# A change to a kernel

A Trainium2 kernel in raw Bass. Each change is traced through the code before it is run; then its result is given, and at the end why.

## The inputs

From the reference program:

~~~python
kernel_name = 'mk_gnn_preln_d4_gnn_r8_c96fd2'
~~~

The reference program's inputs, by name, type and shape:

~~~text
x: float32 [12500, 96]
src: int32 [200000]
dst: int32 [200000]
edge_attr_96: float32 [200000, 96]
L0_gnn_W0: float32 [2, 96, 96]
L0_gnn_b0: float32 [2, 96]
L0_gnn_W1: float32 [2, 96, 96]
L0_gnn_b1: float32 [2, 96]
L0_gnn_W2: float32 [2, 192, 96]
L0_gnn_b2: float32 [2, 96]
L1_gnn_W: float32 [96, 96]
L1_gnn_b: float32 [96]
L2_gnn_W1: float32 [96, 96]
L2_gnn_b1: float32 [96]
L2_gnn_W2: float32 [96, 96]
L2_gnn_b2: float32 [96]
L2_gnn_W3: float32 [96, 96]
L2_gnn_b3: float32 [96]
L3_gnn_Wm1: float32 [192, 96]
L3_gnn_bm1: float32 [96]
L3_gnn_Wm2: float32 [96, 96]
L3_gnn_bm2: float32 [96]
L3_gnn_Wu1: float32 [192, 96]
L3_gnn_bu1: float32 [96]
L3_gnn_Wu2: float32 [96, 96]
L3_gnn_bu2: float32 [96]
~~~

## The kernel

This version passes the check below. Parts that the changes do not touch are left out, as marked.

~~~python
from contextlib import ExitStack
import concourse.bass as bass
from concourse import mybir
F32 = mybir.dt.float32
I32 = mybir.dt.int32
I16 = mybir.dt.int16
BF16 = mybir.dt.bfloat16
FP8 = mybir.dt.float8e4
U8 = mybir.dt.uint8
ALU = mybir.AluOpType
ACT = mybir.ActivationFunctionType
AX = mybir.AxisListType.X
N, D = 12500, 96
E = 200000
NP, NJ = 125, 100
CH = 10
PAIRS = NJ // CH // 2
P = 128
TPG = 8
GE = P * TPG
GROUPS = -(-E // GE)
LAST = E - GE
MASKED = (GROUPS * GE - E) // TPG
WIN = 128
EXTRA = (N - 1) // WIN
DG = GROUPS // 2
DT = DG * TPG
DB = 50
MB, MR = 7, DT // 7
AC = 5
ACW = NJ // AC * WIN
KW = GE + 2 * P
FAR = -1.0e6
# ... lines 34 to 46 stand in the diff
    order, done = [], 0
    for n in range(eights * TPG):
        order.append(("scatter", n))
        upto = -(-(n + 1) * groups // eights)
        order += [("gather", m) for m in range(done, upto)]
        done = upto
    return order
def build(nc, t, out):
    ctx = ExitStack()
    with ctx:
        def sb(name, shape, dt=F32):
            return ctx.enter_context(nc.sbuf_tensor(name, shape, dt))
        def sem(name):
            return ctx.enter_context(nc.semaphore(name))
# ... lines 61 to 73 left out
        AGG = sb("AGG", [D + 1, N + WIN])
# ... lines 75 to 77 left out
        G = sb("G", [P, 2, TPG, D + 1])
        IDX = sb("IDX", [P, 2, TPG], I32)
        QW = sb("QW", [P, 2, D])
        work = sb("work", [P, 11720])
        CW = CH * D
        XC = work[:, 0:CW]
        SQ = work[:, CW:2 * CW]
        H = [work[:, (2 + k) * CW:(3 + k) * CW] for k in range(2)]
        SW = CH * NP
        AGS = [work[0:D + 1, 4 * CW + k * SW:4 * CW + (k + 1) * SW] for k in range(2)]
        HTS = [work[0:D + 1, 4 * CW + (2 + k) * SW:4 * CW + (3 + k) * SW] for k in range(2)]
        QB = G[:, :, :, :].rearrange("p k i f -> p (k i f)")[:, 0:CW]
        R1 = work[:, 8840:9800]
        XL = [work[:, 9800 + k * CW:9800 + (k + 1) * CW] for k in range(2)]
        AB = [work[:, a:a + ACW // 4].bitcast(U8) for a in (2048, 3328, 4608, 8840, 10120)]
        DSB = work[:, 5888:5888 + 3 * D]
        KB = [work[:, 8840 + k * KW:8840 + (k + 1) * KW] for k in range(2)]
        JUNK = work[:, 2048:2048 + 3 * P // 2].bitcast(BF16)
# ... lines 96 to 104 stand in the diff
        XEQ = work[:, 2200:2200 + GROUPS]
        XM = work[:, 2400:2400 + GROUPS]
        XD = work[:, 2600:2600 + 4 * P].rearrange("p (c k) -> p c k", c=4)
        WR = work[:, 4 * CW:4 * CW + 11 * D].rearrange("p (c f) -> p c f", c=11)
        WTR = work[:, 4 * CW + 11 * D:4 * CW + 11 * D + 4 * P].rearrange("p (c k) -> p c k", c=4)
        MS, MD, MF0, MF1, MF2, MF3 = (work[:, 6300 + k * MB * P:6300 + (k + 1) * MB * P] for k in range(6))
        MT = work[:, 2048:2048 + 2 * DT].rearrange("p (c t) -> p c t", c=2)
        IOI = work[:, 3200:3200 + GROUPS + 1].bitcast(I32)
        small = sb("small", [P, 2 * CH * 4])
        st = [small[:, c * 2 * CH:(c + 1) * 2 * CH] for c in range(4)]
        ident = sb("ident", [P, P])
# ... lines 116 to 121 stand in the diff
        rowf = sb("rowf", [1, 4 * GROUPS])
        rowi = sb("rowi", [1, 2 * GROUPS], I32)
        XI = sb("XI", [1, 3 * P], I32)
        NX = sb("NX", [1, 1], I32)
        DEG = sb("DEG", [P, NJ])
        DINV = sb("DINV", [P, NJ])
        RDEG = sb("RDEG", [P, NJ])
        epsc = sb("epsc", [P, 1])
        zcol = sb("zcol", [P, 1])
        mones = sb("mones", [1, P])
        identb = sb("identb", [P, P], BF16)
        KEYC = sb("KEYC", [P, DT])
        ADDR = sb("ADDR", [P, DT], I32)
# ... lines 135 to 154 left out
        PS = ctx.enter_context(nc.psum_tensor("PS", [P, 8, 512], F32))
# ... lines 156 to 175 left out
        n_lo = sem("n_lo")
# ... lines 177 to 190 left out
        s_store = sem("s_store")
        a_idx = sem("a_idx")
        a_rows = [[sem(f"a_rows{s}{k}") for k in range(2)] for s in range(2)]
        a_oh = sem("a_oh")
        a_sum = sem("a_sum")
# ... lines 196 to 205 stand in the diff
        e_msg = sem("e_msg")
        e_idx, e_oh, e_sum, e_acc = (sem(n) for n in ("e_idx", "e_oh", "e_sum", "e_acc"))
        e_rows = [sem(f"e_rows{k}") for k in range(2)]
        f_idx, f_oh, f_sum, f_acc = (sem(n) for n in ("f_idx", "f_oh", "f_sum", "f_acc"))
        f_rows = [sem(f"f_rows{k}") for k in range(2)]
# ... lines 211 to 221 left out
        d_ld = [sem(f"d_ld{m}") for m in range(AC)]
        d_mm = sem("d_mm")
        d_cp = sem("d_cp")
        d_turn = sem("d_turn")
        d_add = sem("d_add")
# ... lines 227 to 235 stand in the diff
        NCH = NJ // CH
        NONE = "the tables are built on the chip from destinations in range"
        def cols(view, j0, n=CH):
            return view[:, 0:N].rearrange("f (p j) -> f j p", j=NJ)[:, bass.ds(j0, n), :]
        def c3(ap):
# ... lines 241 to 245 left out
        def per_block(v):
            return v.rearrange("p (b j) -> p b j", b=2).unsqueeze(3).to_broadcast([NP, 2, 5, D])
# ... lines 248 to 253 left out
        ET = mybir.EngineType
        @block.sync
        def _(sp):
            for name, dst in (("src", SRC[:, :]), ("dst", DSTI)):
# ... lines 258 to 260 left out
                sp.dma_start(dst[:, (GROUPS - 1) * TPG:GROUPS * TPG],
                             t[name][LAST:E].rearrange("(p i) -> p i", i=TPG)).then_inc(s_edges, 16)
            d2 = t["dst"][0:(GROUPS - 1) * GE].rearrange("(a g k) -> a g k", a=1, k=GE)
            sp.dma_start(BASE_I[:, 0:GROUPS - 1], d2[:, :, 0], allow_slow_non_contiguous=True).then_inc(s_rows, 16)
            sp.dma_start(LAST_I[:, 0:GROUPS - 1], d2[:, :, GE - 1], allow_slow_non_contiguous=True).then_inc(s_rows, 16)
            first = (GROUPS - 1) * GE
# ... lines 267 to 270 left out
            for dst, name in ((MS, "src"), (MD, "dst")):
                sp.dma_start(dst[0:MR, :].bitcast(I32).rearrange("r (b e) -> r b e", b=MB),
                             t[name][0:DT * P].rearrange("(b r e) -> r b e", b=MB, e=P)).then_inc(s_m, 16)
            row = lambda ap: ap.rearrange("(a f) -> a f", a=1)
# ... lines 275 to 282 left out
            for dst, src in ((w_l1[0:D], t["L1_gnn_W"]), (w_l1[D:D + 1], row(t["L1_gnn_b"])),
# ... lines 284 to 290 left out
                sp.dma_start(dst, src).then_inc(s_w, 16)
            for k, name in enumerate(("L2_gnn_b1", "L2_gnn_b2", "L2_gnn_b3")):
                sp.dma_start(b_l2[k], row(t[name]).to_broadcast([P, D])).then_inc(s_w, 16)
            stores = [0]
            def node_stores(phase):
                b, m = phase * NCH, 1 + (PHASES[phase] in ("l0b", "l1"))
                with sp.Fori(0, PAIRS) as i:
                    for k in range(2):
                        c = i * 2 + k
                        sp.wait_ge(n_h, c + (b + 1))
                        sp.dma_start(table_rows[:, bass.ds(c * CW, CW)], H[k][0:NP, :]).then_inc(s_store, 16)
                        if m == 2:
                            sp.dma_start(xres[:, bass.ds(c * CW, CW)], XL[k][0:NP, :]).then_inc(s_store, 16)
# ... lines 304 to 311 left out
            sp.dma_start(keys[0, P:P + DT * P].rearrange("(b r e) -> r b e", b=MB, e=P),
                         MF1[0:MR, :].rearrange("r (b e) -> r b e", b=MB)).then_inc(s_key, 16)
# ... lines 314 to 316 left out
            n_extra = load(sp, ET.SP, NX[0:1, 0:1], EXTRA)
            sp.wait_ge(n_lo, 2 + NCH)
# ... lines 319 to 324 left out
            with sp.If(n_extra > 0):
                sp.wait_ge(x_acc, 1 + EXTRA)
# ... lines 327 to 331 left out
            for phase in range(1, 6):
                node_stores(phase)
                b0 = (phase - 1) * DB
                with sp.If(fast > 0):
                    sp.wait_ge(n_lo, 2 + (phase + 1) * NCH)
                    sp.wait_ge(n_tr, 2 + NCH * max(0, phase - 2))
                    sp.wait_ge(s_scat, 16 * DT)
                    with sp.Fori(0, DB) as d:
                        for m in range(AC):
                            sp.wait_ge(d_mm, d * AC + (b0 * AC + m + 1))
# ... lines 342 to 344 left out
            with sp.Fori(0, PAIRS) as i:
                for k in range(2):
                    c = i * 2 + k
                    sp.wait_ge(n_pqc, c + 3)
                    sp.dma_start(table_rows[:, bass.ds(c * CW, CW)], H[k][0:NP, :]).then_inc(s_store, 16)
                    sp.dma_start(q_rows[:, bass.ds(c * CW, CW)], QB[0:NP, :]).then_inc(s_store, 16)
                    sp.dma_start(xres[:, bass.ds(c * CW, CW)], XL[k][0:NP, :]).then_inc(s_store, 16)
                    sp.wait_ge(s_store, c * 48 + (stores[0] + 3) * 16)
                    sp.sem_inc(n_st, 1)
            stores[0] += 3 * NCH
            sp.wait_ge(s_const, 1)
            sp.dma_start(qtable[N:N + WIN, :], QW[:, 1, :]).then_inc(s_x, 16)
            sp.wait_ge(s_x, 16)
            def attributes(row):
                return t["edge_attr_96"][bass.ds(row, GE), :].rearrange("(p i) f -> p (i f)", i=TPG)
            def edge_loads(g, row, k):
                sp.wait_ge(e_sum, g + 1)
# ... lines 362 to 371 stand in the diff
                with sp.Fori(0, EXTRA) as j:
                    sp.wait_ge(x_acc, j + (6 * EXTRA + 1))
                    base = load(sp, ET.SP, XI[0:1, bass.ds(j + P, 1)], N - 1)
                    row = load(sp, ET.SP, XI[0:1, bass.ds(j + 2 * P, 1)], LAST)
                    sp.dma_start(ATTR[0], attributes(row)).then_inc(x_ld, 16)
                    sp.dma_start(QW[:, 0, :], qtable[bass.ds(base, WIN), :]).then_inc(x_ld, 16)
            with sp.Fori(0, PAIRS) as i:
                for k in range(2):
                    c = i * 2 + k
                    sp.wait_ge(n_h, c + (7 * NCH + 1))
                    sp.dma_start(out_rows[:, bass.ds(c * CW, CW)], H[k][0:NP, :]).then_inc(s_store, 16)
# ... lines 383 to 385 left out
        def _(pool):
            pool.memset(QW[:, :, :], 0.0).then_inc(s_const, 1)
            pool.memset(AGG[:, :], 0.0).then_inc(s_const, 1)
            pool.memset(G[:, :, :, D:D + 1], 1.0).then_inc(s_const, 1)
# ... lines 390 to 396 left out
            pool.memset(ident[:, :], 0.0).then_inc(s_const, 1)
# ... lines 398 to 400 left out
            pool.wait_ge(s_dv, SETUP_ADDR)
# ... lines 402 to 404 left out
            n_extra = load(pool, ET.Pool, NX[0:1, 0:1], EXTRA)
            def gather(k, i, done):
                pool.indirect_dma_start(G[:, k, i, 0:D], None, table,
                                        bass.IndirectOffsetOnAxis(ap=IDX[:, k, i:i + 1], axis=0)).then_inc(done, 16)
            def group(k, when, idx, done):
                pool.wait_ge(idx, when)
                pool.nop(nofuse=True)
                for i in range(TPG):
                    gather(k, i, done)
# ... lines 414 to 417 left out
            def first_aggregation():
                pool.wait_ge(n_st, 2 + NCH)
# ... lines 420 to 450 left out
            def aggregation(a):
                pool.wait_ge(n_st, 2 + (a + 1) * NCH)
# ... lines 453 to 462 left out
            def edge_network():
                pool.wait_ge(n_st, 2 + 7 * NCH)
# ... lines 465 to 470 left out
            def node(phase):
# ... lines 472 to 474 left out
                def load_x(c, k):
                    pool.wait_ge(n_st, c + (h0 + 1))
                    pool.nop(nofuse=True)
                    pool.dma_start(XL[k][0:NP, :], src[:, bass.ds(c * CW, CW)]).then_inc(n_xl[k], 16)
                def split(c, k):
# ... lines 480 to 483 left out
                    pool.wait_ge(n_lo, c + (h0 + 2))
# ... lines 485 to 488 left out
                    pool.tensor_tensor(parts[:, :, 2, :], c3(R1), parts[:, :, 1, :], ALU.subtract).then_inc(n_lo, 1)
# ... lines 490 to 502 left out
                load_x(NCH - 1, 1)
                split(NCH - 2, 0)
                split(NCH - 1, 1)
            pool.sem_inc(n_lo, 2)
            node(0)
            first_aggregation()
            pool.wait_ge(s_fast, 1)
            fast = load(pool, ET.Pool, FAST[0:1, 0:1], 1)
            for a in range(1, 6):
                node(a)
                aggregation(a)
            node(6)
            edge_network()
            node(7)
        @block.scalar
        def _(act):
            act.sem_inc(n_ev, 1)
            act.sem_inc(n_rel, 1)
            act.sem_inc(n_hts, 1)
            act.wait_ge(s_const, 11)
            act.wait_ge(s_zmem, 1)
            def clear_block(d):
                act.dma_start(amat_rows[bass.ds(d * P, P), :].rearrange("p (m n) -> p m n", m=AC),
                              ZERO.unsqueeze(1).to_broadcast([P, AC, ACW])).then_inc(s_zero, 16)
            with act.Fori(0, EARLY) as d:
                clear_block(d)
            count = {"xc": 0, "ev": 0, "uns": 0}
            def aggregated(a):
                if a == 0:
                    act.wait_ge(a_acc, 2 + GROUPS)
                    with act.If(n_extra > 0):
                        act.wait_ge(x_acc, 1 + EXTRA)
                else:
# ... lines 536 to 538 left out
                    with act.Else():
                        act.wait_ge(a_acc, 2 + (a + 1) * GROUPS)
                        with act.If(n_extra > 0):
                            act.wait_ge(x_acc, 1 + (a + 1) * EXTRA)
            def node(phase):
# ... lines 544 to 549 left out
                def stage(c, k):
# ... lines 551 to 556 left out
                    if clear:
                        act.wait_ge(n_ags, c + (q0 + 1))
                        act.nop(nofuse=True)
                        act.activation(cols(AGG[0:D], c * CH), zcol[0:D, 0:1].unsqueeze(2).to_broadcast([D, CH, NP]),
                                       ACT.Copy).then_inc(n_cleared, 1)
                    if unsplit:
                        stage_input(c + (uns0 + 1), k)
                def step(c, k):
# ... lines 565 to 578 left out
                    act.activation(parts[:, :, 0, :], c3(H[k]), ACT.Copy).then_inc(n_hi, 1)
                    if turn:
                        act.wait_ge(n_tr, c + (ev0 + 3))
                        if name == "l2c":
                            hs = HTS[k][0:D, :].rearrange("f (j p) -> f j p", j=CH)
                            act.wait_ge(n_pqc, c + 1)
                            dst = [hs[:, 0:4, :], hs[:, 4:8, :], hs[:, 8:10, :]]
                        else:
                            dst = [cols(AGG[0:D], c * CH + b, n) for b, n in ((0, 4), (4, 4), (8, 2))]
# ... lines 588 to 592 left out
                def second_part(c):
# ... lines 594 to 598 left out
                    act.activation(parts[:, :, 1, :], c3(R1), ACT.Copy).then_inc(n_mid, 1)
# ... lines 600 to 618 left out
            def index(g, k, when, used, done, first=0):
                act.wait_ge(used, when)
                act.nop(nofuse=True)
                act.activation(IDX[:, k, :], SRC[:, bass.ds(g * TPG + first * TPG, TPG)], ACT.Copy).then_inc(done, 1)
            def first_indices():
# ... lines 624 to 629 left out
                def fill(s, k, landed):
# ... lines 631 to 635 left out
                    act.activation(SVALF[:, k, :], MULT[:, bass.ds(s * TPG, TPG)], ACT.Copy).then_inc(s_val, 1)
                    act.wait_ge(s_val, s + 1)
                    act.nop(nofuse=True)
                    act.activation(SVAL[:, k, :].bitcast(FP8), SVALF[:, k, :], ACT.Copy, saturate=False).then_inc(s_fill, 1)
# ... lines 640 to 657 left out
            def beside_dense(a):
                g0, b0 = (a - 1) * DG, (a - 1) * DB
                def copy_sums(d):
                    act.wait_ge(d_mm, d * AC + (b0 + 2) * AC)
                    act.activation(DSB, PS[:, 2, 0:3 * D], ACT.Copy).then_inc(d_cp, 1)
                for k in range(2):
                    index(k, k, g0 + k + 1, f_sum, f_idx, first=DG)
                with act.Fori(0, DG // 2 - 1) as i:
                    copy_sums(i)
                    for k in range(2):
                        index(i * 2 + (k + 2), k, i * 2 + (g0 + k + 3), f_sum, f_idx, first=DG)
                copy_sums(DG // 2 - 1)
                copy_sums(DG // 2)
# ... lines 671 to 696 stand in the diff
                        act.wait_ge(a_sum, 2 + (a + 1) * GROUPS)
                    else:
                        act.wait_ge(e_sum, 2 + GROUPS)
                    with act.Fori(0, EXTRA) as j:
                        act.wait_ge(x_acc, j + (a * EXTRA + 1))
                        g = load(act, ET.Activation, XI[0:1, bass.ds(j, 1)], GROUPS - 1)
                        act.nop(nofuse=True)
# ... lines 704 to 710 stand in the diff
            first_indices()
            extras(0)
            act.wait_ge(s_dv, DEGREES)
            act.activation(DINV[0:NP, :], DEG[0:NP, :], ACT.Sqrt).then_inc(s_rt, 1)
            act.wait_ge(s_fast, 1)
            fast = load(act, ET.Activation, FAST[0:1, 0:1], 1)
            for a in range(1, 6):
                aggregated(a - 1)
                node(a)
                with act.If(fast > 0):
# ... lines 721 to 729 left out
            with act.Fori(0, PAIRS) as i:
                for k in range(2):
                    c = i * 2 + k
                    act.wait_ge(n_out, c + (6 * NCH + 1))
# ... lines 734 to 740 left out
        def _(dve):
            dve.sem_inc(n_read, 2)
            dve.sem_inc(a_acc, 2)
            dve.memset(work[:, 5408:5408 + ACW // 4], 0.0).then_inc(s_zmem, 1)
            dve.sem_inc(x_acc, 1)
# ... lines 746 to 749 left out
            def link(ins):
                steps[0] += 1
                ins.then_inc(s_dv, 1)
                dve.wait_ge(s_dv, steps[0])
# ... lines 754 to 763 left out
            link(dve.tensor_tensor_scan(C_ROW, ones[0:1, 0:1].to_broadcast([1, GROUPS]), NE_ROW, 0.0,
                                        ALU.mult, ALU.add))
            link(dve.tensor_tensor(CX_ROW, C_ROW, NE_ROW, ALU.subtract))
            link(dve.tensor_copy(NX[0:1, 0:1], C_ROW[:, GROUPS - 1:GROUPS]))
            assert steps[0] == SETUP_ROWS
            dve.wait_ge(s_pe, 1)
            link(dve.tensor_copy(XTAB[:, 0:2, :], PS[:, 0, 0:2 * GROUPS].rearrange("p (c g) -> p c g", c=2)))
            link(dve.tensor_copy(XTAB[:, 2, :], PS[:, 1, 0:GROUPS]))
# ... lines 772 to 777 stand in the diff
            link(dve.tensor_scalar(XEQ, XTAB[:, 0, :], PCOL[:, 0:1], None, ALU.is_le))
            link(dve.reduce_sum(gj, XEQ, AX))
            link(dve.tensor_scalar(XEQ, IOF[:, :], gj, None, ALU.is_equal))
            link(dve.tensor_tensor(XM, XEQ, XTAB[:, 1, :], ALU.mult))
            link(dve.reduce_sum(cx, XM, AX))
            link(dve.tensor_tensor(XM, XEQ, XTAB[:, 2, :], ALU.mult))
            link(dve.reduce_sum(gb, XM, AX))
            link(dve.tensor_tensor(used, PCOL[:, 0:1], XTAB[:, 0, GROUPS - 1:GROUPS], ALU.is_lt))
            link(dve.tensor_tensor(shift, PCOL[:, 0:1], cx, ALU.subtract))
            link(dve.tensor_scalar(shift, shift, 1.0, float(WIN), ALU.add, ALU.mult))
            link(dve.tensor_scalar(four[0], gj, float(GROUPS - 1), None, ALU.min))
            link(dve.tensor_tensor(gb, gb, shift, ALU.add))
            link(dve.tensor_tensor(four[1], gb, used, ALU.mult))
# ... lines 791 to 808 left out
            ms, md, f0, f1, f2, f3 = (v[0:MR, :] for v in (MS, MD, MF0, MF1, MF2, MF3))
            ms, md = ms.bitcast(I32), md.bitcast(I32)
            stt = dve.scalar_tensor_tensor
# ... lines 812 to 834 left out
            for c, dst in enumerate((KEYC[:, :], MT[:, 0, :], MT[:, 1, :])):
                dve.wait_ge(s_pe, 5 + c)
                for b, (b0, b1) in enumerate(((0, 4), (4, MB))):
                    link(dve.tensor_copy(dst[:, b0 * MR:b1 * MR], PS[:, 2 * c + b, 0:(b1 - b0) * MR]))
            link(dve.tensor_scalar(MT[:, 1, :], MT[:, 1, :], float(P * NJ * WIN), None, ALU.mult))
            link(dve.tensor_copy(MT[:, 0, :].bitcast(I32), MT[:, 0, :]))
            link(dve.tensor_copy(MT[:, 1, :].bitcast(I32), MT[:, 1, :]))
            assert steps[0] == SETUP_ADDR
            gap, top, none, ok, mdeg = (okrow[:, k:k + 1] for k in range(5))
            link(dve.tensor_tensor(NE_ROW[:, 0:DG], BASE_F[:, 1:DG + 1], BASE_F[:, 0:DG], ALU.subtract))
            link(dve.reduce_max(gap, NE_ROW[:, 0:DG], AX))
            link(dve.tensor_scalar(gap, gap, 512.0, None, ALU.is_le))
            link(dve.tensor_scalar(top, BASE_F[:, DG:DG + 1], float(DB * WIN), None, ALU.is_lt))
# ... lines 848 to 853 stand in the diff
                link(dve.memset(HTS[k][D:D + 1, :], 1.0))
            dve.sem_inc(s_ready, 1)
            assert steps[0] == SETUP_DONE
            count = {"chain": 0, "xc": 0, "tr": 0, "xl": 0}
            def node(phase):
                name = PHASES[phase] if phase < 7 else "fin"
                ch0, xc0, tr0 = count["chain"], count["xc"], count["tr"]
                q0, h0 = (phase - 1) * NCH, phase * NCH
# ... lines 862 to 866 left out
                def chunk(i, k):
# ... lines 868 to 873 left out
                    def stats(src, view):
# ... lines 875 to 882 left out
                        if view == 4:
                            dve.tensor_tensor(c4(XC), src, per_block(mean), ALU.add).then_inc(n_xc, 1)
                        else:
                            dve.tensor_tensor(c3(XC), src, per_block3(mean), ALU.add).then_inc(n_xc, 1)
                        dve.wait_ge(n_sq, v)
                        dve.reduce_sum(st[1][0:NP, 0:CH], c3(SQ), AX).then_inc(n_var, 1)
                        dve.wait_ge(n_sd, v)
                        then(dve.reciprocal(st[3][0:NP, 0:CH], st[2][0:NP, 0:CH]))
                    def h_free():
                        dve.wait_ge(n_st, c + (h0 + 1))
                        dve.wait_ge(n_tr, c + (tr0 + 1) if turn else tr0 + 2)
                        dve.wait_ge(n_lo, c + (h0 + 1) if name != "fin" else h0 + 2)
# ... lines 895 to 902 left out
                    if name == "l0a":
                        stats(prod, 4)
                        h_free()
                        dve.tensor_tensor(c4(H[k]), prod, per_block(inv), ALU.mult).then_inc(n_h, 1)
                        dve.wait_ge(n_h, c + (h0 + 1))
                        dve.sem_inc(n_read, 1)
                    elif name == "fin":
                        h_free()
                        dve.tensor_tensor(c4(H[k]), xk.rearrange("p (b j f) -> p b j f", b=2, f=D), prod,
                                          ALU.add).then_inc(n_h, 1)
                        dve.wait_ge(n_h, c + (h0 + 1))
                        dve.sem_inc(n_read, 1)
                    else:
                        if name == "l0b":
                            stats(prod, 4)
                            dve.tensor_tensor(c4(XC), prod, per_block(inv), ALU.mult).then_inc(n_read, 1)
                        elif name == "l1":
                            dve.tensor_tensor(c4(XC), prod, per_block(RDEG[0:NP, bass.ds(c * CH, CH)]),
                                              ALU.mult).then_inc(n_read, 1)
                        elif name != "in":
                            dve.tensor_tensor(c4(XC), prod, per_block(dinv), ALU.mult).then_inc(n_read, 1)
# ... lines 924 to 939 left out
                        dve.scalar_tensor_tensor(out=c3(H[k]), in0=c3(XC), scalar=0.0, in1=per_block3(scale),
                                                 op0=ALU.max, op1=ALU.mult).then_inc(n_h, 1)
                        dve.wait_ge(n_h, c + (h0 + 1))
                        if name == "l2c":
                            dve.wait_ge(n_pq, c + 1)
                            dve.wait_ge(n_st, c + (h0 + 2))
                            dve.wait_ge(n_lo, c + (h0 + 3))
# ... lines 947 to 949 left out
                with dve.Fori(0, PAIRS) as i:
# ... lines 951 to 953 left out
                count["chain"] += chain_n * NCH
                count["xc"] += stats_n * NCH
                count["tr"] += turn * NCH
            def one_hot(dst, rel):
                return dve.tensor_tensor(dst, IOF[:, 0:WIN].unsqueeze(1).to_broadcast([P, TPG, WIN]),
                                         rel.unsqueeze(2).to_broadcast([P, TPG, WIN]), ALU.is_equal)
# ... lines 960 to 974 stand in the diff
                                      ALU.mult).then_inc(done, 1)
            def ready(a):
                dve.wait_ge(n_st, 2 + (a + 1) * NCH)
                dve.wait_ge(n_lo, 2 + (a + 1) * NCH)
                dve.wait_ge(n_tr, 2 + count["tr"])
                dve.wait_ge(n_ev, 1 + count["tr"])
                if a:
                    dve.wait_ge(n_cleared, {1: 1, 2: 2, 6: 3}.get(a, 2) * NCH)
            def make(g, k, when, used, done, first=0):
                dve.wait_ge(used, when)
                one_hot(OH[k], REL[:, bass.ds(g * TPG + first * TPG, TPG)]).then_inc(done, 1)
            def add(g, k, v, sums, accs, rows, net=False, first=0, dense=None):
                base = load(dve, ET.DVE, BASE_I[0:1, bass.ds(g + first, 1)], N - 1)
                dve.wait_ge(sums, v + 3)
                dve.wait_ge(accs, v + 2)
                if dense is not None:
                    dve.wait_ge(d_add, dense)
                accumulate(rows, base, EWIN if net else PS[0:rows, k, 0:WIN]).then_inc(accs, 1)
            def extras(a, rows, net=False):
                with dve.If(n_extra > 0):
                    with dve.Fori(0, EXTRA) as j:
                        v = j + (a * EXTRA + 1)
                        g = load(dve, ET.DVE, XI[0:1, bass.ds(j, 1)], GROUPS - 1)
                        base = load(dve, ET.DVE, XI[0:1, bass.ds(j + P, 1)], N - 1)
                        dve.wait_ge(x_acc, v)
                        dve.tensor_scalar(XREL[:, :], REL[:, bass.ds(g * TPG, TPG)], SHIFT[:, bass.ds(j, 1)], None,
                                          ALU.subtract).then_inc(x_sub, 1)
# ... lines 1002 to 1009 stand in the diff
                        accumulate(rows, base, EWIN if net else PS[0:rows, 0, 0:WIN]).then_inc(x_acc, 1)
                    dve.wait_ge(x_acc, (a + 1) * EXTRA + 1)
            def first_aggregation():
                def values(i, k):
                    dve.wait_ge(s_kb[k], i * 16 + 16)
                    for n in range(TPG):
                        tile = i * (2 * TPG) + (k * TPG + n)
                        dve.wait_ge(s_cnt, tile + 2 * TPG)
                        dve.tensor_scalar(JUNK, KB[k][:, n * P:(n + 3) * P], KEYC[:, bass.ds(tile, 1)], None,
                                          ALU.is_equal, ALU.add, accum_out=MULT[:, bass.ds(tile, 1)]).then_inc(s_cnt, 1)
                ready(0)
                make(0, 0, 1, a_sum, a_oh)
                with dve.Fori(0, DG // 2) as i:
# ... lines 1023 to 1036 left out
            def aggregation(a):
                ready(a)
                with dve.If(fast > 0):
                    g0, b0 = (a - 1) * DG, (a - 1) * DB
                    def add_block(d, v):
# ... lines 1042 to 1045 left out
                        dve.tensor_tensor(block_cols, block_cols, PS[0:D, 3, 0:WIN], ALU.add).then_inc(d_add, 1)
                    def pair(i, last=False):
# ... lines 1048 to 1059 left out
                    pair(DG // 2 - 1, last=True)
                    add_block(DB - 1, g0 + DG)
                with dve.Else():
                    g0 = a * GROUPS
                    make(0, 0, g0 + 1, a_sum, a_oh)
                    with dve.Fori(0, GROUPS // 2 - 1) as i:
                        for k in range(2):
                            g = i * 2 + k
                            make(g + 1, 1 - k, g + (g0 + 2), a_sum, a_oh)
                            add(g, k, g + g0, a_sum, a_acc, D)
                    make(GROUPS - 1, 1, g0 + GROUPS, a_sum, a_oh)
                    add(GROUPS - 2, 0, g0 + GROUPS - 2, a_sum, a_acc, D)
# ... lines 1072 to 1096 stand in the diff
                extras(6, D, net=True)
            node(0)
            n_extra = load(dve, ET.DVE, NX[0:1, 0:1], EXTRA)
            first_aggregation()
# ... lines 1101 to 1106 stand in the diff
            assert steps[0] == DEGREES
            dve.wait_ge(s_rt, 1)
            link(dve.reciprocal(DINV[0:NP, :], DINV[0:NP, :]))
            dve.wait_ge(s_pe, 8)
            link(dve.reduce_max(mdeg, PS[0:1, 7, 0:P], AX))
            link(dve.tensor_scalar(mdeg, mdeg, MULT_MAX, None, ALU.is_le))
            link(dve.tensor_tensor(ok, ok, mdeg, ALU.mult))
# ... lines 1114 to 1120 left out
                aggregation(a)
            node(6)
            edge_network()
            node(7)
        @block.tensor
# ... lines 1126 to 1132 stand in the diff
            pe.matmul(PS[:, 0, 0:2 * GROUPS], ones[0:1, :], rowf[:, 0:2 * GROUPS], start=True, stop=True)
            pe.matmul(PS[:, 1, 0:GROUPS], ones[0:1, :], BASE_F, start=True, stop=True).then_inc(s_pe, 1)
            pe.wait_ge(s_dv, SETUP_EXTRA)
            pe.matmul(PS[:, 2, :], ones[:, :], XD, start=True, stop=True).then_inc(s_pe, 1)
            pe.wait_ge(s_w, 16 * 32)
            for m in range(4):
                last = pe.transpose(PS[0:D, 3, m * P:m * P + D + 1], WR[0:D + 1, m, :], ident[0:D + 1, 0:D + 1])
# ... lines 1140 to 1152 left out
            n_extra = load(pe, ET.PE, NX[0:1, 0:1], EXTRA)
            count = {"tr": 0, "uns": 0}
            def node(phase):
# ... lines 1156 to 1199 left out
                def turned(c, k):
                    pe.wait_ge(n_h, c + (h0 + 1))
                    pe.wait_ge(n_ev, c + (tr0 + 1))
                    if name == "l2c":
                        pe.wait_ge(n_pqc, c + 2)
                    for j in range(CH):
                        last = pe.transpose(PS[0:D, 4 + j // 4, (j % 4) * NP:(j % 4 + 1) * NP],
                                            H[k][0:NP, j * D:(j + 1) * D], ident[0:NP, 0:NP])
                    last.then_inc(n_tr, 1)
                    if name == "l2c":
                        pe.wait_ge(n_ev, c + (tr0 + 2))
                        for half, b0 in ((0, 2 * k), (1, 4)):
                            for j in range(CH):
                                last = pe.matmul(PS[0:NP, b0 + j // 5, (j % 5) * D:(j % 5 + 1) * D],
                                                 HTS[k][0:D, j * NP:(j + 1) * NP],
                                                 w_m1[:, half * D:(half + 1) * D], start=True, stop=True)
                        last.then_inc(n_pq, 1)
                if name == "fin":
                    pe.wait_ge(e_acc, 2 + GROUPS)
                    with pe.If(n_extra > 0):
                        pe.wait_ge(x_acc, 1 + 7 * EXTRA)
# ... lines 1221 to 1224 left out
                else:
# ... lines 1226 to 1230 left out
                    product(NCH - 1, 1)
                    turned(NCH - 2, 0)
                    turned(NCH - 1, 1)
                count["tr"] += turn * NCH
                count["uns"] += NCH * (name in ("l0a", "l0b", "fin"))
            def window_sums(k, rows, done):
                for i in range(TPG):
                    last = pe.matmul(PS[0:rows, k, 0:WIN], G[:, k, i, 0:rows], OH[k][:, i, :],
                                     start=(i == 0), stop=(i == TPG - 1))
                last.then_inc(done, 1)
            def turn_one_hots(k, done):
                for i in range(TPG):
# ... lines 1243 to 1262 stand in the diff
                    for i in range(4 * b, 4 * b + 4):
                        last = pe.matmul(PS[:, OUT_B[b], (i % 4) * D:(i % 4 + 1) * D], RT[:, i * P:(i + 1) * P],
                                         w_m2, start=True, stop=True)
                    last.then_inc(done, 1)
            def message_sums(k, v, msg, done):
                for i in range(TPG):
                    if i % 4 == 0:
                        pe.wait_ge(msg, v + (i // 4 + 1))
                    last = pe.matmul(EWIN, MSG[:, i, :], OH[k][:, i, :], start=(i == 0), stop=(i == TPG - 1))
                last.then_inc(done, 1)
            def group(k, v, landed, rows_sem, oh, sums, accs, rows):
                pe.wait_ge(oh, v + 1)
                pe.wait_ge(rows_sem, landed)
                pe.wait_ge(accs, v + 1)
                window_sums(k, rows, sums)
            def all_groups(a, rows):
# ... lines 1279 to 1282 left out
                with pe.If(n_extra > 0):
                    pe.wait_ge(a_acc, 2 + (a + 1) * GROUPS)
                    with pe.Fori(0, EXTRA) as j:
                        pe.wait_ge(x_oh, j + (a * EXTRA + 1))
                        pe.wait_ge(x_rows[a // 4], j * (16 * TPG) + (a % 4 * EXTRA + 1) * 16 * TPG)
                        window_sums(0, rows, x_sum)
            def with_dense(a):
# ... lines 1290 to 1293 left out
                def dense(d, pieces, later=True):
                    for m in pieces:
# ... lines 1296 to 1304 left out
                        last.then_inc(d_mm, 1)
                def turn_sums(d):
                    pe.wait_ge(d_cp, d + (b0 + 1))
                    pe.wait_ge(d_add, d + (b0 + 1))
                    for m in range(3):
                        last = pe.matmul(PS[0:D, 3, 0:WIN], DSB[:, m * D:(m + 1) * D], ident[:, :],
                                         start=(m == 0), stop=(m == 2))
                    last.then_inc(d_turn, 1)
                pe.wait_ge(n_lo, 2 + (a + 1) * NCH)
                pe.wait_ge(n_read, 2 + a * NCH)
                dense(0, range(AC), later=False)
                with pe.Fori(0, DG // 2) as i:
                    gathered(i, 0)
                    turn_sums(i)
                    dense(i + 1, range(3))
                    gathered(i, 1)
# ... lines 1321 to 1348 stand in the diff
                        pe.wait_ge(x_oh, j + (6 * EXTRA + 1))
# ... lines 1350 to 1357 stand in the diff
            pe.wait_ge(s_dv, DEGREES)
            pe.transpose(PS[0:1, 7, 0:P], col[:, 5:6], ident[:, :]).then_inc(s_pe, 1)
            pe.wait_ge(s_fast, 1)
            fast = load(pe, ET.PE, FAST[0:1, 0:1], 1)
            for a in range(1, 6):
                node(a)
                with pe.If(fast > 0):
# ... lines 1365 to 1390 left out
~~~

## The check

Each version is built for the chip and then run in the instruction-level simulator with its race detector on. The run must end, and the outputs must be finite and agree with the reference within bounds. A version can fail by a data race, a semaphore race, a deadlock, NaN or inf, wrong values, a read of memory that it has not written, or a refusal by the build. The simulator fills memory that was never written with NaN and refuses most reads of bytes that still belong to an earlier tile. The race detector takes semaphore waits and drains, with what follows from them, as order. Queue order serves between TensorE's matmuls and transposes, except in the row-tile case below; on another engine it does not order a compute instruction's write after an earlier compute instruction's read, whatever the distance. It also counts as data races, when nothing orders them, two engines on one PSUM bank and 32-partition quadrant, reads included; two matmuls from different row tiles of one tiling mode into one bank and quadrant; and two Pool instructions in which different Q7 cores both read or both write the same 16 partitions, the cores being counted from each operand's start partition. A wait on an engine's compute instruction covers its earlier compute instructions. Most reads of SBUF or PSUM bytes last written under another tensor's name are refused, padding included.

## Change 1, to the kernel above

~~~diff
--- before.py
+++ after.py
@@ -34,13 +34,13 @@
 EPS = 1e-5
 MULT_MAX = 16.0
 SETUP_ROWS = 10
-SETUP_EXTRA = SETUP_ROWS + 4 + 16 + 4
+SETUP_EXTRA = SETUP_ROWS + 5 + 16 + 4
 SETUP_TURNED = SETUP_EXTRA + 3
 SETUP_KEYS = SETUP_TURNED + 6 + 1 + 4
 SETUP_PLACES = SETUP_KEYS + 16
 SETUP_ADDR = SETUP_PLACES + 9
-SETUP_DONE = SETUP_ADDR + 7 + 2
-DEGREES = SETUP_DONE + 4
+SETUP_DONE = SETUP_ADDR + 7 + 2 + 3
+DEGREES = SETUP_DONE + 5
 EARLY, PLAIN = 12, 26
 MG, ME, MIXED = 14, 8, 12
 def mixed_order(groups, eights):
@@ -96,9 +96,9 @@
         ZERO = work[:, 5408:5408 + ACW // 4].bitcast(U8)
         OH = [work[:, k * TPG * WIN:(k + 1) * TPG * WIN].rearrange("p (i w) -> p i w", i=TPG) for k in range(2)]
         ATTR = [work[:, 2048 + k * TPG * D:2048 + (k + 1) * TPG * D] for k in range(2)]
-        OHT = work[:, 3584:3584 + GE]
-        MSG = work[:, 4608:4608 + TPG * D].rearrange("p (i f) -> p i f", i=TPG)
-        PRE = work[:, 5376:5376 + TPG * D].rearrange("p (i f) -> p i f", i=TPG)
+        OHT = [work[:, 3584 + k * GE:3584 + (k + 1) * GE] for k in range(2)]
+        DROW = [work[:, 8840 + k * GE:8840 + (k + 1) * GE].bitcast(I32) for k in range(2)]
+        MSG = work[:, 10888:10888 + TPG * D].rearrange("p (i f) -> p i f", i=TPG)
         RT = work[0:D + 1, 4 * CW + 2 * SW:4 * CW + 2 * SW + GE]
         DSTI = work[:, 0:GROUPS * TPG].bitcast(I32)
         XTAB = work[:, 1600:1600 + 3 * GROUPS].rearrange("p (c g) -> p c g", c=3)
@@ -116,6 +116,7 @@
         ones = sb("ones", [P, P])
         IOF = sb("IOF", [P, GROUPS])
         PCOL = sb("PCOL", [P, 1])
+        PLACE = sb("PLACE", [P, GROUPS])
         SHIFT = sb("SHIFT", [P, P])
         XREL = sb("XREL", [P, TPG])
         col = sb("col", [P, 12])
@@ -196,10 +197,8 @@
         a_acc = sem("a_acc")
         e_attr = [sem(f"e_attr{k}") for k in range(2)]
         e_q = [sem(f"e_q{k}") for k in range(2)]
-        e_turn = sem("e_turn")
+        e_dst = [sem(f"e_dst{k}") for k in range(2)]
         e_oht = sem("e_oht")
-        e_q2e = sem("e_q2e")
-        e_add = sem("e_add")
         e_pre = sem("e_pre")
         e_rel = sem("e_rel")
         e_out = sem("e_out")
@@ -227,9 +226,9 @@
         x_rows = [sem("x_rows0"), sem("x_rows1")]
         x_idx, x_sub, x_oh, x_sum, x_acc = (
             sem(n) for n in ("x_idx", "x_sub", "x_oh", "x_sum", "x_acc"))
-        x_ld, x_turn, x_oht, x_q2e, x_add, x_pre, x_rel, x_out, x_msg = (
-            sem(n) for n in ("x_ld", "x_turn", "x_oht", "x_q2e", "x_add", "x_pre", "x_rel", "x_out", "x_msg"))
-        TURN_B, Q_B, PRE_B, OUT_B = (0, 4), (2, 3), (5, 6), (1, 7)
+        x_ld, x_turn, x_oht, x_pre, x_rel, x_out, x_msg = (
+            sem(n) for n in ("x_ld", "x_turn", "x_oht", "x_pre", "x_rel", "x_out", "x_msg"))
+        TURN_B, PRE_B, OUT_B = (0, 4), ((5, 6), (2, 3)), (1, 7)
         EWIN = PS[0:D, OUT_B[0], 4 * D:4 * D + WIN]
         HE = GE // 2
         PHASES = ["in", "l0a", "l0b", "l1", "l2a", "l2b", "l2c"]
@@ -362,10 +361,23 @@
                 base = load(sp, ET.SP, BASE_I[0:1, bass.ds(g, 1)], N - 1)
                 sp.dma_start(ATTR[k], attributes(row)).then_inc(e_attr[k], 16)
                 sp.dma_start(QW[:, k, :], qtable[bass.ds(base, WIN), :]).then_inc(e_q[k], 16)
-            with sp.Fori(0, GROUPS // 2 - 1) as i:
+            def destinations(g, row, k):
+                if g is not None:
+                    sp.wait_ge(e_oht, g - 1)
+                sp.dma_start(DROW[k], t["dst"][bass.ds(row, GE)].rearrange("(a e) -> a e", a=1).to_broadcast([P, GE])
+                             ).then_inc(e_dst[k], 16)
+            sp.wait_ge(n_lo, 2 + 7 * NCH)
+            destinations(None, 0, 0)
+            for g in range(2):
+                edge_loads(g, g * GE, g)
+                destinations(None if g == 0 else 2, (g + 1) * GE, 1 - g)
+            with sp.Fori(1, GROUPS // 2 - 1) as i:
                 for k in range(2):
-                    edge_loads(i * 2 + k, (i * 2 + k) * GE, k)
+                    g = i * 2 + k
+                    edge_loads(g, g * GE, k)
+                    destinations(g + 1, (g + 1) * GE, 1 - k)
             edge_loads(GROUPS - 2, (GROUPS - 2) * GE, 0)
+            destinations(GROUPS - 1, LAST, 1)
             edge_loads(GROUPS - 1, LAST, 1)
             with sp.If(n_extra > 0):
                 sp.wait_ge(e_acc, 2 + GROUPS)
@@ -671,26 +683,25 @@
             def copy_turned(when, turned, done):
                 act.wait_ge(turned, when)
                 for b in range(2):
-                    last = act.activation(OHT[:, b * HE:(b + 1) * HE], PS[:, TURN_B[b], :], ACT.Copy)
+                    last = act.activation(OHT[0][:, b * HE:(b + 1) * HE], PS[:, TURN_B[b], :], ACT.Copy)
                 last.then_inc(done, 1)
-            def relu(v, pre, done):
+            def relu(v, k, pre, done):
                 for b in range(2):
                     act.wait_ge(pre, v + (b + 1))
-                    act.activation(RT[0:D, b * HE:(b + 1) * HE], PS[0:D, PRE_B[b], :], ACT.Relu,
+                    act.activation(RT[0:D, b * HE:(b + 1) * HE], PS[0:D, PRE_B[k][b], :], ACT.Relu,
                                    bias=bcols[:, 0:1]).then_inc(done, 1)
             def edge_network():
                 index(0, 0, 2, e_sum, e_idx)
                 index(1, 1, 2, e_sum, e_idx)
-                copy_turned(1, e_turn, e_oht)
                 with act.Fori(0, GROUPS // 2 - 1) as i:
                     for k in range(2):
                         g = i * 2 + k
-                        relu(g * 2, e_pre, e_rel)
-                        index(g + 2, k, g * 2 + 2, e_add, e_idx)
-                        copy_turned(g + 2, e_turn, e_oht)
-                relu(GROUPS * 2 - 4, e_pre, e_rel)
-                copy_turned(GROUPS, e_turn, e_oht)
-                relu(GROUPS * 2 - 2, e_pre, e_rel)
+                        index(g + 2, k, g * 2 + 2, e_pre, e_idx)
+                        act.wait_ge(e_out, g * 2 + 2)
+                        relu(g * 2, k, e_pre, e_rel)
+                for g in (GROUPS - 2, GROUPS - 1):
+                    act.wait_ge(e_out, g * 2 + 2)
+                    relu(g * 2, g % 2, e_pre, e_rel)
             def extras(a):
                 with act.If(n_extra > 0):
                     if a < 6:
@@ -704,7 +715,7 @@
                         act.activation(IDX[:, 0, :], SRC[:, bass.ds(g * TPG, TPG)], ACT.Copy).then_inc(x_idx, 1)
                         if a == 6:
                             copy_turned(j + 1, x_turn, x_oht)
-                            relu(j * 2, x_pre, x_rel)
+                            relu(j * 2, 0, x_pre, x_rel)
             node(0)
             act.wait_ge(s_ready, 1)
             n_extra = load(act, ET.Activation, NX[0:1, 0:1], EXTRA)
@@ -772,6 +783,7 @@
             link(dve.tensor_tensor(REL[:, :].rearrange("p (g i) -> p g i", i=TPG),
                                    REL[:, :].rearrange("p (g i) -> p g i", i=TPG),
                                    XTAB[:, 2, :].unsqueeze(2).to_broadcast([P, GROUPS, TPG]), ALU.subtract))
+            link(dve.tensor_scalar(PLACE[:, :], XTAB[:, 2, :], PCOL[:, 0:1], None, ALU.add))
             link(dve.memset(REL[0:MASKED, (GROUPS - 1) * TPG:GROUPS * TPG], FAR))
             gj, cx, gb, used, shift = (col[:, k:k + 1] for k in range(5))
             four = [col[:, 8 + k:9 + k] for k in range(4)]
@@ -848,6 +860,10 @@
             link(dve.tensor_scalar(none, C_ROW[:, GROUPS - 1:GROUPS], 0.0, None, ALU.is_equal))
             link(dve.tensor_tensor(ok, gap, top, ALU.mult))
             link(dve.tensor_tensor(ok, ok, none, ALU.mult))
+            ends = md.rearrange("r (b e) -> r b e", e=P)
+            link(dve.memset(col[:, 6:7], 0.0))
+            link(dve.tensor_tensor(f3[:, 0:MB], ends[:, :, 0], ends[:, :, P - 1], ALU.is_equal))
+            link(dve.reduce_max(col[0:MR, 6:7], f3[:, 0:MB], AX))
             dve.wait_ge(s_addr, 1)
             dve.wait_ge(s_key, 48)
             for k in range(2):
@@ -960,15 +976,9 @@
             def accumulate(rows, base, sums):
                 window = AGG[0:rows, bass.ds(base, WIN)]
                 return dve.tensor_tensor(window, window, sums, ALU.add)
-            def hidden_sum(k, v, q2e, done):
+            def messages(k, v, outs, done, first=0):
                 for b in range(2):
-                    dve.wait_ge(q2e, v + (b + 1))
-                    dve.tensor_tensor(PRE[:, 4 * b:4 * b + 4, :],
-                                      PS[:, Q_B[b], 0:4 * D].rearrange("p (i f) -> p i f", f=D),
-                                      G[:, k, 4 * b:4 * b + 4, 0:D], ALU.add).then_inc(done, 1)
-            def messages(k, v, outs, done):
-                for b in range(2):
-                    dve.wait_ge(outs, v + (b + 1))
+                    dve.wait_ge(outs, v + (b + 1 + first))
                     dve.tensor_tensor(MSG[:, 4 * b:4 * b + 4, :],
                                       PS[:, OUT_B[b], 0:4 * D].rearrange("p (i f) -> p i f", f=D),
                                       ATTR[k][:, 4 * b * D:4 * (b + 1) * D].rearrange("p (i f) -> p i f", f=D),
@@ -1002,8 +1012,6 @@
                         dve.wait_ge(x_sub, v)
                         one_hot(OH[0], XREL[:, :]).then_inc(x_oh, 1)
                         if net:
-                            dve.wait_ge(x_rows[1], j * (16 * TPG) + (2 * EXTRA + 1) * 16 * TPG)
-                            hidden_sum(0, j * 2, x_q2e, x_add)
                             dve.wait_ge(x_ld, j * 32 + 32)
                             messages(0, j * 2, x_out, x_msg)
                         dve.wait_ge(x_sum, v)
@@ -1072,25 +1080,27 @@
                     add(GROUPS - 1, 1, g0 + GROUPS - 1, a_sum, a_acc, D)
                     extras(a, D)
             def edge_network():
-                def hidden(g, k, pair):
-                    dve.wait_ge(e_rows[k], pair * (16 * TPG) + 16 * TPG)
-                    hidden_sum(k, g * 2, e_q2e, e_add)
+                def turned(g, k, pair):
+                    dve.wait_ge(e_dst[k], pair * 16 + 16)
+                    dve.wait_ge(e_pre, g * 2)
+                    dve.tensor_scalar(OHT[k].rearrange("w (i p) -> w i p", i=TPG),
+                                      DROW[k].rearrange("w (p i) -> w i p", i=TPG), PLACE[:, bass.ds(g, 1)], None,
+                                      ALU.is_equal).then_inc(e_oht, 1)
                 def message(g, k, pair):
                     dve.wait_ge(e_attr[k], pair * 16 + 16)
-                    messages(k, g * 2, e_out, e_msg)
+                    messages(k, g * 2, e_out, e_msg, 2)
                 ready(6)
-                make(0, 0, 1, e_sum, e_oh)
-                make(1, 1, 2, e_sum, e_oh)
-                hidden(0, 0, 0)
+                for k in range(2):
+                    turned(k, k, 0)
+                    make(k, k, k + 1, e_sum, e_oh)
                 with dve.Fori(0, GROUPS // 2 - 1) as i:
                     for k in range(2):
                         g = i * 2 + k
+                        turned(g + 2, k, i + 1)
                         message(g, k, i)
-                        hidden(g + 1, 1 - k, i + k)
                         add(g, k, g, e_sum, e_acc, D, net=True)
                         make(g + 2, k, g + 3, e_sum, e_oh)
                 message(GROUPS - 2, 0, GROUPS // 2 - 1)
-                hidden(GROUPS - 1, 1, GROUPS // 2 - 1)
                 add(GROUPS - 2, 0, GROUPS - 2, e_sum, e_acc, D, net=True)
                 message(GROUPS - 1, 1, GROUPS // 2 - 1)
                 add(GROUPS - 1, 1, GROUPS - 1, e_sum, e_acc, D, net=True)
@@ -1101,6 +1111,7 @@
             dve.wait_ge(s_degl, 16)
             dve.wait_ge(s_cnt, DT + 2 * TPG)
             link(dve.reduce_max(col[:, 5:6], MULT[:, :], AX))
+            link(stt(out=col[:, 5:6], in0=col[:, 6:7], scalar=2.0 * MULT_MAX, in1=col[:, 5:6], op0=ALU.mult, op1=ALU.max))
             link(dve.tensor_scalar(RDEG[0:NP, :], DEG[0:NP, :], 1.0, None, ALU.max))
             link(dve.reciprocal(RDEG[0:NP, :], RDEG[0:NP, :]))
             link(dve.tensor_scalar(DEG[0:NP, :], DEG[0:NP, :], 1.0, None, ALU.add))
@@ -1126,7 +1137,7 @@
         def _(pe):
             pe.sem_inc(n_out, 2)
             pe.sem_inc(n_tr, 2)
-            for s, v in ((a_sum, 2), (e_sum, 2), (f_sum, 2), (d_mm, AC)):
+            for s, v in ((a_sum, 2), (e_sum, 2), (f_sum, 2), (e_out, 2), (d_mm, AC)):
                 pe.sem_inc(s, v)
             pe.wait_ge(s_const, 11)
             pe.wait_ge(s_dv, SETUP_ROWS)
@@ -1243,20 +1254,14 @@
                     last = pe.transpose(PS[:, TURN_B[i // 4], (i % 4) * P:(i % 4 + 1) * P], OH[k][:, i, :],
                                         ident[:, :])
                 last.then_inc(done, 1)
-            def q_to_edges(k, done):
-                for i in range(TPG):
-                    last = pe.matmul(PS[:, Q_B[i // 4], (i % 4) * D:(i % 4 + 1) * D], OHT[:, i * P:(i + 1) * P],
-                                     QW[:, k, :], start=True, stop=True)
-                    if i % 4 == 3:
-                        last.then_inc(done, 1)
-            def turn_hidden(v, added, done):
-                for i in range(TPG):
-                    if i % 4 == 0:
-                        pe.wait_ge(added, v + (i // 4 + 1))
-                    last = pe.transpose(PS[0:D, PRE_B[i // 4], (i % 4) * P:(i % 4 + 1) * P], PRE[:, i, :],
-                                        ident[:, :])
-                    if i % 4 == 3:
-                        last.then_inc(done, 1)
+            def hidden(k, done):
+                for b in range(2):
+                    bank = PRE_B[k][b]
+                    pe.matmul(PS[0:D, bank, :], QW[:, k, :], OHT[k][:, b * HE:(b + 1) * HE], start=True, stop=False)
+                    for i in range(4):
+                        last = pe.matmul(PS[0:D, bank, i * P:(i + 1) * P], G[:, k, 4 * b + i, 0:D], ident[:, :],
+                                         start=False, stop=(i == 3))
+                    last.then_inc(done, 1)
             def edge_out(v, rel, done):
                 for b in range(2):
                     pe.wait_ge(rel, v + (b + 1))
@@ -1321,28 +1326,24 @@
                     dense(i + 1, range(3, AC))
                 turn_sums(DB - 1)
             def edge_network():
-                def q_part(g, k, pair):
+                def hidden_layer(g, k, pair):
                     pe.wait_ge(e_oht, g + 1)
                     pe.wait_ge(e_q[k], pair * 16 + 16)
-                    q_to_edges(k, e_q2e)
-                def group(g, k, pair, last=False):
-                    turn_hidden(g * 2, e_add, e_pre)
-                    if not last:
-                        pe.wait_ge(e_oh, g + 2)
-                        turn_one_hots(1 - k, e_turn)
+                    pe.wait_ge(e_rows[k], pair * (16 * TPG) + 16 * TPG)
+                    hidden(k, e_pre)
+                def rest(g, k):
                     pe.wait_ge(e_acc, g + 2)
                     edge_out(g * 2, e_rel, e_out)
-                    if not last:
-                        q_part(g + 1, 1 - k, pair + k)
+                    pe.wait_ge(e_oh, g + 1)
                     message_sums(k, g * 2, e_msg, e_sum)
-                pe.wait_ge(e_oh, 1)
-                turn_one_hots(0, e_turn)
-                q_part(0, 0, 0)
+                hidden_layer(0, 0, 0)
                 with pe.Fori(0, GROUPS // 2 - 1) as i:
                     for k in range(2):
-                        group(i * 2 + k, k, i)
-                group(GROUPS - 2, 0, GROUPS // 2 - 1)
-                group(GROUPS - 1, 1, GROUPS // 2 - 1, last=True)
+                        hidden_layer(i * 2 + k + 1, 1 - k, i + k)
+                        rest(i * 2 + k, k)
+                hidden_layer(GROUPS - 1, 1, GROUPS // 2 - 1)
+                rest(GROUPS - 2, 0)
+                rest(GROUPS - 1, 1)
                 with pe.If(n_extra > 0):
                     pe.wait_ge(e_acc, 2 + GROUPS)
                     with pe.Fori(0, EXTRA) as j:
@@ -1350,8 +1351,8 @@
                         turn_one_hots(0, x_turn)
                         pe.wait_ge(x_oht, j + 1)
                         pe.wait_ge(x_ld, j * 32 + 32)
-                        q_to_edges(0, x_q2e)
-                        turn_hidden(j * 2, x_add, x_pre)
+                        pe.wait_ge(x_rows[1], j * (16 * TPG) + (2 * EXTRA + 1) * 16 * TPG)
+                        hidden(0, x_pre)
                         edge_out(j * 2, x_rel, x_out)
                         message_sums(0, j * 2, x_msg, x_sum)
             all_groups(0, D + 1)
~~~

### Trace

1. Hunks in order.
- Constants: `SETUP_EXTRA` +1, `SETUP_DONE` +3, `DEGREES` +1 more.
- `work` map: `OHT` doubled (3584..5632), `DROW` at 8840..10888, `MSG` moved to 10888..11656, `PRE` gone.
- `PLACE` [P,196] added.
- Semaphores: `e_turn`, `e_q2e`, `e_add` out, `e_dst[2]` in; `x_q2e`, `x_add` out. Banks: `Q_B` gone, `PRE_B` is ((5,6),(2,3)).
- SP: `destinations` loads. ACT: `relu` takes k, new `e_out` waits, `index` waits `e_pre`.
- DVE: `PLACE`, the `ends` test through `f3` and `col[:,6]`, `turned`, `message` with `first=2`, one `stt` before `DEGREES`.
- PE: `e_out` starts at 2, `hidden` accumulates Q and P parts, loop reordered. Extras follow.

2. Counts. `PLACE` is one link (5). `ends` adds memset, tensor_tensor, reduce_max: 3. After `SETUP_DONE` the links are reduce_max, stt, max, reciprocal, add: 5. The asserts agree.

3. Space. `MSG` ends at 10888+768=11656, below 11720. `PLACE` adds 784 bytes per partition: small growth.

4. Algebra. `OHT` column i*P+p is edge p*8+i, as `"w (p i) -> w i p"` gives. `hidden` computes QW^T·OHT, 96x512, one full bank with `start=True`, then adds G^T over 128-column pieces with `start=False`. The bits of the bank are set by the first matmul, so all four add. Masked edges of group 195 may match `PLACE`, but their `OH` rows are zero through `FAR`. The int32 `DROW` compares exactly in fp32, since values are below 12500.

5. `DROW` reuse. GROUPS is 196. g=0 loads DROW[0], then DROW[1]; destinations(2) waits `e_oht` 1, so turned(0) is done; destinations(3) waits 2. The Fori runs i=1..96, reaching destinations(194), then 195 with LAST. Each `e_dst[k]` load is issued after the earlier one was waited for, so no increments mix. Closed by `sp.wait_ge(e_oht, g - 1)`.

6. Does the loop lock up? turned(1) waits `e_pre` 2, which is hidden(0), needing only `e_oht` 1, `e_q[0]` and the rows. In trip g, turned(g+2) waits 2g+4, i.e. hidden(g+1), which PE issues before rest(g) and which needs turned(g+1). SP edge_loads(g+1) needs `e_sum` g+2, i.e. sum g-1, done before DVE's add(g-1). ACT relu(g) waits `e_out` 2g+2, i.e. edge_out(g-1) with the start of 2. Last: turned(195) waits 390, hidden(194), issued in the trip for g=193. No cycle.

7. WAR inside the loop. RT: `act.wait_ge(e_out, g * 2 + 2)`. PRE banks: hidden(g+2) follows rest(g), which waited `e_rel` 2g+2. Banks 1 and 7: `pe.wait_ge(e_acc, g + 2)` means add(g-1) is done. messages waits 2g+3 and 2g+4, right with start 2. `G` and `IDX`: index(g+2) waits hidden(g). `MSG`: add(g-1) waited for sum g-1. `OH`: `e_sum` g+3. ATTR and QW: `e_sum` g+1. All ordered.

8. Entry to the edge phase. `DROW` lies over R1 (8840..9800) and XL (9800..11720). SP waits `n_lo` 2+7*NCH, so the splits that read R1 are done; XL stores were waited for by `s_store`. AGS and H under `OHT` are covered by `ready(6)`. Entry is sound.

9. Exit from the edge phase. What writes XL next? Pool `node(7)`: `pool.wait_ge(n_st, c + (h0 + 1))` is 71 and 72 for c=0,1; `n_st` is already 72 before the edge network (Pool's own `n_st, 2 + 7 * NCH`). Pool's last gather group needs `e_idx` for 195, which ACT gives after `e_pre` 388, hidden(193). turned(195) reads DROW[1] (9864..10888) only after `e_pre` 390, and messages 194 and 195 write `MSG` (10888..11656) later still. An XL load at 9800..11720 issued after the last gathers is not ordered with either by any printed wait. Before the change nothing in the edge phase used 8840..11720 (MSG was 4608..5376, PRE 5376..6144), so no wait was needed there. The Pool lines 465-470 and 490-502 are left out, so a wait there, for example on a node-7 result, cannot be excluded.

10. Does the `wait_ge(n_st)` help? It counts stores of earlier chunks, not `e_acc` or `e_msg`; PE's `e_acc` 2+GROUPS wait in "fin" holds PE, not Pool. The question stays open toward a race: the Pool DMA write against DVE's DROW read and MSG write, and PE's MSG read.

11. Setup: `f3[:, 0:MB]` is written at 10780..10787 of partitions 0..111. MF3 starts at 6300+5*896=10780, inside XL[1] (10760..11720). The write comes after `SETUP_ADDR`, while Pool's printed wait is `s_dv, SETUP_ADDR`, after which it goes on to `node(0)`. If node 0 loads XL there and no left-out wait comes first, its DMA meets the new DVE write unordered. DVE's `s_key` and `s_addr` waits stand after the new write. Lines 402-404 and the start of `n_st` are left out. `md` (7196..8092) is read before the HTS memsets on DVE itself. `ends` only lowers `ok`, which selects the slow path and stays correct.

12. Extras: `copy_turned` writes OHT[0] after `e_acc` is complete; `hidden(0, x_pre)` waits `x_rows[1]` and `x_ld`; PRE_B[0] is used by both sides; `messages` uses `first=0` with `x_out` starting at 0. Consistent.

13. Weighing. The arithmetic, counts and loop protocol hold. Two reuses of the XL columns lack a printed ordering: f3 at setup and DROW/MSG against Pool's node-7 prefetch. The setup one would be met first; the node-7 one has the wider overlap. Both would be data races. Hidden Pool waits could close them, so the forecast is a data race with moderate confidence.

Verdict before the run: it fails with a data race (chance of passing: 42 in 100).

### Result

The version failed with a data race.

~~~text
RaceCondition: Single-core race (core 0)
WRITE(work) without proper synchronization with prior op READ(work) which is DVE instruction #3978, but this WRITE is only synchronized with DVE instructions through #3975. The current op is SDMA packets on SWDGE queue 0 (qPoolDynamic) engines 0,1,2,3,4,5,6,7,8,9,10,11,12,13,14,15 (#7880 on engine 0).
Prior Instruction I-8705 : DVE TensorScalarPtr out=[dt.float32@work_set+3584:[[11720, 128], [1, 1024]]] in=[dt.int32@work_set+8840:[[11720, 128], [1, 8], [8, 128]], dt.float32@PLACE_set:R[DVE_tmp_8708][[196, 128], [1, 1]]] op0=AluOpType.is_equal reverse0=False op1=AluOpType.bypass reverse1=False apply_transpose=False is_tensor_scalar_addr=False is_scalar_tensor_tensor=False is_tensor_tensor_scan=False negate_second_output=False  update:S[e_oht]++1
Current Instruction I-3651 :  PL DMACopy out=[dt.float32@work_set+9800:[[11720, 125], [1, 960]]] in=[dt.float32@xres_set:[[9600, 125], [1, 960]]] queue=qPoolDynamic mode=Copy oob_is_err=True cce_op=AluOpType.bypass single_packet=False ant_dge_precooked=False  update:S[n_xl0]+=16
~~~

## Trying a fix

Step 9 found this. The SWDGE write at 9800 (`n_xl0`) is `XL[0]`; DVE #3978 is `turned(194)` reading `DROW[0]`, 8840..9864. Coverage stops at #3975, `messages` 191. Before `node(7)` Pool needs all groups finished, and `MSG`'s extras too; waiting there covers both `XL` buffers.

~~~diff
--- before.py
+++ after.py
@@ -526,4 +526,7 @@
             node(6)
             edge_network()
+            pool.wait_ge(e_acc, 2 + GROUPS)
+            with pool.If(n_extra > 0):
+                pool.wait_ge(x_acc, 1 + 7 * EXTRA)
             node(7)
         @block.scalar
~~~

The last `add` follows every `turned` and `messages` on DVE and waits for PE's last sum, so `e_acc` at 2 + GROUPS covers the `DROW` reads and the `MSG` writes and reads. `x_acc` at 1 + 7 * EXTRA does so for extras. PE's "fin" uses the same counts. Pool has issued its edge gathers by then, so no cycle appears. A hidden second race in left-out node lines is the main risk. Chance of passing: 86 in 100.

The patched version passed the check.

The pass bears out that Pool's new waits close the reported race on `DROW`; it ran in the simulator, not on a chip. That the load of `XL[1]` was unordered with `MSG` as well is read from the code, with lines of Pool's `node` left out; no message reports it. The messages do not show whether a run took the `x_acc` branch. The patch cures the fault and keeps the whole change. It gives up the overlap of node 7's XL loads with the last groups. XL[0] meets only `DROW`, so its load need not wait for `MSG`; the patch holds back both loads.

## Why change 1 failed

The check's rule decides: only semaphore waits and drains, with what follows from them, order a write after an earlier read on another engine. In the passing kernel `OHT`, `MSG` and `PRE` lay below column 6144, clear of XL, so Pool needed no such wait. The change put `DROW` and `MSG` on the columns of `XL` and gave Pool none: `index(195)`, which releases the last gathers, and turned(194) both wait for `e_pre` at 388, and neither waits for the other.

On a chip the load could overwrite destinations that `turned` has yet to read: the Trainium skill, under "Trainium Architecture — The Big Picture", calls unsynchronised concurrent access to one memory a real hazard. No version was run on a chip.

The trace in hindsight. The forecast of a data race was right, and step 9 decided it. It named turned(195) on `DROW[1]`; the reported pair is turned(194) on `DROW[0]`, over columns 9800 to 9864.

Step 13 is false in part, where it says "The setup one would be met first" and "Both would be data races". The patched version keeps the `f3` write to 10780 to 10787 unchanged and passes, so that write is ordered or never meets the load; which one rests on left-out lines. Step 11 left it conditional.

Steps 9 and 10 rested partly on left-out Pool lines; the failing run settles that no wait there closed the gap.

To carry over. When a buffer is placed on columns that a later DMA writes, check that the waits of the engine that issues the DMA, with what follows from them, cover the final reads and writes of every buffer on those columns, including a partial overlap of a few columns.
